# A change to a kernel

A Trainium2 kernel in raw Bass for eight cores. Each change is traced through the code before it is run; then its result is given, and at the end why.

## The inputs

From the reference program:

~~~python
kernel_name = 'mk_dlrm_tower_d1_rec_r8_9563c3'
~~~

The reference program's inputs, by name, type and shape, before any split over the cores:

~~~text
dense_ctx: float32 [2048, 16]
ids: int32 [2048, 39]
tbl_0: float32 [125000, 16]
tbl_1: float32 [125000, 16]
tbl_2: float32 [1250, 16]
tbl_3: float32 [12500, 16]
tbl_4: float32 [12500, 16]
tbl_5: float32 [12500, 16]
tbl_6: float32 [1000, 16]
tbl_7: float32 [125000, 16]
tbl_8: float32 [12500, 16]
tbl_9: float32 [125000, 16]
tbl_10: float32 [1250, 16]
tbl_11: float32 [1250, 16]
tbl_12: float32 [125000, 16]
tbl_13: float32 [1250, 16]
tbl_14: float32 [12500, 16]
tbl_15: float32 [125000, 16]
tbl_16: float32 [1000, 16]
tbl_17: float32 [125000, 16]
tbl_18: float32 [1250, 16]
tbl_19: float32 [125000, 16]
tbl_20: float32 [125000, 16]
tbl_21: float32 [1000, 16]
tbl_22: float32 [1250, 16]
tbl_23: float32 [12500, 16]
tbl_24: float32 [12500, 16]
tbl_25: float32 [1250, 16]
tbl_26: float32 [12500, 16]
tbl_27: float32 [1250, 16]
tbl_28: float32 [1250, 16]
tbl_29: float32 [1000, 16]
tbl_30: float32 [1250, 16]
tbl_31: float32 [125000, 16]
tbl_32: float32 [1250, 16]
tbl_33: float32 [12500, 16]
tbl_34: float32 [1250, 16]
tbl_35: float32 [1000, 16]
tbl_36: float32 [1250, 16]
tbl_37: float32 [1250, 16]
tbl_38: float32 [125000, 16]
W_top1: float32 [272, 512]
b_top1: float32 [512]
W_top2: float32 [512, 256]
b_top2: float32 [256]
W_top3: float32 [256, 1]
L0_rec_w0: float32 [39, 39, 128]
L0_rec_w1: float32 [39, 64, 128]
L0_rec_w2: float32 [39, 64, 128]
L0_rec_b0: float32 [128]
L0_rec_b1: float32 [128]
L0_rec_b2: float32 [128]
~~~

## The kernel

This version passes the check below.

~~~python
from collections import namedtuple
from contextlib import ExitStack
import concourse.bass as bass
from concourse import mybir
F32 = mybir.dt.float32
F32R = mybir.dt.float32r
I32 = mybir.dt.int32
ALU = mybir.AluOpType
ACT = mybir.ActivationFunctionType
AX_X = mybir.AxisListType.X
CORES = 8
P = 128
FIELDS = 39
D = 16
S = 128
HALF = S // 2
ROWS = 256
CHUNKS = 16
CHUNK_ROWS = [ROWS // CHUNKS] * CHUNKS
ROW0 = [sum(CHUNK_ROWS[:c]) for c in range(CHUNKS)]
RW = CHUNK_ROWS[0]
W = RW * D
JT = 3
T0 = 7
ROWS0 = JT * FIELDS
LAST0 = (JT - 1) * FIELDS
PARTS0 = [range(0, 4), range(4, T0)]
XROWS = 64
TK = 20
GT = 5
PARTS = TK // GT
SPLIT = [3, 2, 3, 2]
MAX_SPLIT = max(SPLIT)
SPLITS = sum(SPLIT)
WHOLES = TK - SPLITS
SPLIT_TILES = [(layer, part * GT + at) for layer in (1, 2) for part in range(PARTS) for at in range(SPLIT[part])]
WHOLE_TILES = [(layer, part * GT + at) for layer in (1, 2) for part in range(PARTS) for at in range(SPLIT[part], GT)]
PRODS = 5
HIGHS = 5
LOWS = 5
AHEAD = 3
SLOTS = AHEAD * PARTS
LAG = 2
STEP = P // RW
LOOKUPS = -(-FIELDS // STEP)
N_LOOKUPS = CHUNKS * LOOKUPS
LOOKUP0 = [c * LOOKUPS for c in range(CHUNKS)]
AGAIN = -(-(JT * T0 - 1) // STEP)
GATHER_FIRST = 4
WARM = 16
Group = namedtuple("Group", "layer chunk part")
def lookups(c):
    return [(f0, min(STEP, FIELDS - f0)) for f0 in range(0, FIELDS, STEP)]
def sequence():
    order = [Group(0, 0, part) for part in range(len(PARTS0))]
    for c in range(CHUNKS):
        order += [Group(1, c, part) for part in range(PARTS)]
        if c + 1 < CHUNKS:
            order += [Group(0, c + 1, part) for part in range(len(PARTS0))]
        if c:
            order += [Group(2, c - 1, part) for part in range(PARTS)]
    return order + [Group(2, CHUNKS - 1, part) for part in range(PARTS)]
GROUPS = sequence()
INDEX = {g: n for n, g in enumerate(GROUPS)}
def first_of(layer, c):
    return INDEX[Group(layer, c, 0)]
def last_of(layer, c):
    return INDEX[Group(layer, c, (len(PARTS0) if layer == 0 else PARTS) - 1)]
SUBS = [n for n, g in enumerate(GROUPS) if g.layer]
SUB_OF = {n: s for s, n in enumerate(SUBS)}
def subs_until(n):
    return sum(m <= n for m in SUBS)
def tiles_in(g):
    return len(PARTS0[g.part]) if g.layer == 0 else GT
def split_at(layer, part):
    return (layer - 1) * SPLITS + sum(SPLIT[:part])
def whole_at(layer, part):
    return (layer - 1) * WHOLES + sum(GT - many for many in SPLIT[:part])
def build(nc, dense_t_in, ids, table, w0_fwd, w0_swp, w12, small, wt1, wt2, out):
    H1 = wt1.shape[1]
    H2 = wt2.shape[1]
    M1, M2 = H1 // P, H2 // P
    ctx = ExitStack()
    with ctx:
        def sb(name, shape, dt=F32):
            return ctx.enter_context(nc.sbuf_tensor(name, shape, dt))
        def bank(name):
            return ctx.enter_context(nc.psum_tensor(name, [P, 512], F32))
        def sem(name):
            return ctx.enter_context(nc.semaphore(name))
        x0_rows = nc.dram_tensor("x0_rows", (CHUNKS * XROWS * W,), F32, kind="Internal")
        w0_sb = sb("w0_sb", [P, T0, S])
        w_whole = sb("w_whole", [P, 2 * WHOLES, S])
        w_high = sb("w_high", [P, 2 * SPLITS, S], F32R)
        w_low = sb("w_low", [P, 2 * SPLITS, S], F32R)
        ids_sb = sb("ids_sb", [P, 2, N_LOOKUPS], I32)
        rows_sb = sb("rows_sb", [P, N_LOOKUPS], I32)
        emb = sb("emb", [P, N_LOOKUPS, D])
        pair0 = sb("pair0", [P, 2, T0, W])
        x0_three = sb("x0_three", [P, 2, W])
        xh = sb("xh", [P, SLOTS, GT, W])
        prod = sb("prod", [P, PRODS, GT, W])
        high = sb("high", [P, HIGHS, MAX_SPLIT, W], F32R)
        low = sb("low", [P, LOWS, MAX_SPLIT, W], F32R)
        direct01 = sb("direct01", [P, 2, W])
        direct2 = sb("direct2", [P, 2, W])
        sum01 = sb("sum01", [P, ROWS])
        sum2 = sb("sum2", [P, ROWS])
        small_sb = sb("small_sb", [P, small.shape[1]])
        dense_t = sb("dense_t", [D, ROWS])
        wt1_sb = sb("wt1_sb", [P, 2, H1])
        wt1d_sb = sb("wt1d_sb", [D, H1])
        wt2_sb = sb("wt2_sb", [P, M1, H2])
        h1 = sb("h1", [P, M1, ROWS])
        h2 = sb("h2", [P, M2, ROWS])
        y_sb = sb("y_sb", [1, ROWS])
        bias_sb = small_sb[:, 0:3]
        bt1_sb = small_sb[:, 3:3 + M1]
        bt2_sb = small_sb[:, 3 + M1:3 + M1 + M2]
        wt3_sb = small_sb[:, 3 + M1 + M2:3 + M1 + 2 * M2].unsqueeze(2)
        PIECES = 2
        stage = [xh[:, 2 * PARTS + i].rearrange("p t w -> p (t w)")[:, 0:SPLITS * S]
                 .rearrange("p (t s) -> p t s", s=S) for i in range(PIECES)]
        w0_swapped = prod[:, PRODS - 1].rearrange("p t w -> p (t w)")[:, 0:T0 * S].rearrange("p (t s) -> p t s", s=S)
        z0, z1, z2 = bank("z0"), bank("z1"), [bank("z2_even"), bank("z2_odd")]
        x0_ps = bank("x0_ps")
        xk1 = bank("xk1")
        xk2 = [bank("xk2_even"), bank("xk2_odd")]
        h1_ps = [b[:, 0:ROWS] for b in (z0, z1, xk1, x0_ps)]
        h2_ps = [b[:, 0:ROWS] for b in xk2]
        y_ps = z0[0:1, ROWS:2 * ROWS]
        s_ids = [sem(f"ids_loaded{i}") for i in range(2)]
        s_rows = sem("table_rows_ready")
        s_w0 = sem("w0_loaded")
        s_stage = [sem(f"w_stage_loaded{i}") for i in range(PIECES)]
        s_whole = sem("w_whole_loaded")
        s_small = sem("small_loaded")
        s_w0zero = sem("w0_zeroed")
        s_w0sum = sem("w0_summed")
        s_whigh = sem("w_high_ready")
        s_wlow = sem("w_low_ready")
        s_wzero = sem("w_whole_zeroed")
        s_gather = [sem(f"looked_up{c}") for c in range(CHUNKS)]
        s_x0 = [sem(f"x0_stored{i}") for i in range(2)]
        s_three = [sem(f"x0_three_loaded{i}") for i in range(2)]
        s_pair0 = [sem(f"pair0_loaded{i}") for i in range(2)]
        s_xh = [sem(f"xh_loaded{slot}") for slot in range(SLOTS)]
        s_x0ps = sem("x0_ps_ready")
        s_xk1 = sem("xk1_ready")
        s_xk2 = sem("xk2_ready")
        s_prod = sem("products_made")
        s_high = sem("highs_made")
        s_low = sem("lows_made")
        s_main = sem("groups_summed")
        s_lowsum = sem("lows_summed")
        s_z = [sem(f"z{layer}_read") for layer in range(3)]
        s_red01 = sem("direct01_reduced")
        s_red2 = sem("direct2_reduced")
        s_top = sem("top_weights_loaded")
        s_h1 = sem("h1_products")
        s_h1a = sem("h1_ready")
        s_h2 = sem("h2_products")
        s_h2a = sem("h2_ready")
        s_y = sem("y_products")
        s_ya = sem("y_ready")
        s_out = sem("out_stored")
        block = ctx.enter_context(nc.Block())
        def x0_at(c, field):
            return (c * XROWS + field) * W
        def xh_slot(c, part):
            return (c * PARTS + part) % SLOTS
        def xh_loads(c):
            return 2 * 16 * (c // AHEAD + 1)
        def z_of(layer, c):
            return (z0, z1, z2[c % 2])[layer][:, 0:W]
        def prod_tiles(n):
            g = GROUPS[n]
            return prod[0:ROWS0 if g.layer == 0 else P, n % PRODS, 0:tiles_in(g), :]
        def prod_sub(s):
            many = SPLIT[GROUPS[SUBS[s]].part]
            return prod[:, SUBS[s] % PRODS, 0:many, :]
        def high_sub(s):
            return high[:, s % HIGHS, 0:SPLIT[GROUPS[SUBS[s]].part], :]
        def low_sub(s):
            return low[:, s % LOWS, 0:SPLIT[GROUPS[SUBS[s]].part], :]
        def piece(i):
            return slice(i * SPLITS, (i + 1) * SPLITS)
        @block.sync
        def _(sp):
            for i, some in enumerate((slice(0, LOOKUPS), slice(LOOKUPS, N_LOOKUPS))):
                sp.dma_start(ids_sb[:, :, some], ids[:, :, some]).then_inc(s_ids[i], 16)
            def store_x0(c):
                sp.wait_ge(s_gather[c], 16 * LOOKUPS)
                full, used = LOOKUPS - 1, RW * lookups(c)[-1][1]
                for field, n0, n1, rows in ((0, 0, full, P), (0, full, LOOKUPS, used), (FIELDS, 0, AGAIN, P)):
                    sp.dma_start(bass.AP(x0_rows, x0_at(c, field) + n0 * P * D, [[D, rows], [P * D, n1 - n0], [1, D]]),
                                 emb[0:rows, LOOKUP0[c] + n0:LOOKUP0[c] + n1, :]).then_inc(s_x0[c % 2], 16)
            def wait_stored(c):
                sp.wait_ge(s_x0[c % 2], 16 * 3 * (c // 2 + 1))
            def load_pair0(c):
                wait_stored(c)
                if c >= 2:
                    sp.wait_ge(s_prod, last_of(0, c - 2) + 1)
                    sp.wait_ge(s_x0ps, c - 1)
                for j in range(JT):
                    sp.dma_start(x0_three[j * FIELDS:(j + 1) * FIELDS, c % 2, :],
                                 bass.AP(x0_rows, x0_at(c, 0), [[W, FIELDS], [1, W]])).then_inc(s_three[c % 2], 16)
                for j in range(JT):
                    sp.dma_start(pair0[j * FIELDS:(j + 1) * FIELDS, c % 2],
                                 bass.AP(x0_rows, x0_at(c, j * T0), [[W, FIELDS], [1, T0 * W]])
                                 ).then_inc(s_pair0[c % 2], 16)
            def load_xh(c, part):
                slot = xh_slot(c, part)
                for lo, field in ((0, 2 * part), (HALF, 2 * part + 1)):
                    sp.dma_start(xh[lo:lo + HALF, slot],
                                 bass.AP(x0_rows, x0_at(c, field * GT), [[0, HALF], [1, GT * W]])
                                 ).then_inc(s_xh[slot], 16)
            store_x0(0)
            for c in range(AHEAD):
                load_pair0(c)
                store_x0(c + 1)
                if c == AHEAD - 1:
                    sp.wait_ge(s_wlow, PIECES)
                for part in range(PARTS):
                    load_xh(c, part)
            sp.dma_start(wt1_sb[:], wt1[0:2 * P, :].rearrange("(k p) m -> p k m", p=P)).then_inc(s_top, 16)
            sp.dma_start(wt1d_sb[:], wt1[2 * P:2 * P + D, :]).then_inc(s_top, 16)
            sp.dma_start(wt2_sb[:], wt2.rearrange("(k p) m -> p k m", p=P)).then_inc(s_top, 16)
            for c in range(3, CHUNKS):
                load_pair0(c)
                if c + 1 < CHUNKS:
                    store_x0(c + 1)
                for part in range(PARTS):
                    sp.wait_ge(s_prod, INDEX[Group(2, c - AHEAD, part)] + 1)
                    load_xh(c, part)
            sp.wait_ge(s_ya, 1)
            sp.dma_start(out.rearrange("b o -> o b"), y_sb[:]).then_inc(s_out, 16)
            sp.wait_ge(s_out, 16)
        @block.gpsimd
        def _(pool):
            def look_up(at):
                pool.indirect_dma_start(emb[:, at, :], None, table,
                                        bass.IndirectOffsetOnAxis(ap=rows_sb[:, at:at + 1], axis=0)
                                        ).then_inc(s_gather[at // LOOKUPS], 16)
            for i, some in enumerate((slice(0, LOOKUPS), slice(LOOKUPS, N_LOOKUPS))):
                pool.wait_ge(s_ids[i], 16)
                pool.tensor_tensor(rows_sb[:, some], ids_sb[:, 0, some], ids_sb[:, 1, some], ALU.add).then_inc(s_rows, 1)
                pool.wait_ge(s_rows, i + 1)
                for n in range(some.start, min(some.stop, GATHER_FIRST * LOOKUPS)):
                    look_up(n)
            at = GATHER_FIRST * LOOKUPS
            for s in range(len(SUBS)):
                pool.wait_ge(s_high, s + 1)
                if s >= LOWS:
                    pool.wait_ge(s_lowsum, s - LOWS + 1)
                pool.tensor_tensor(low_sub(s), prod_sub(s), high_sub(s).bitcast(F32), ALU.subtract).then_inc(s_low, 1)
                if at < N_LOOKUPS and s % (2 * PARTS) < LOOKUPS:
                    look_up(at)
                    at += 1
        @block.scalar
        def _(act):
            act.dma_start(w0_sb[0:ROWS0], w0_fwd).then_inc(s_w0, 16)
            act.dma_start(w0_swapped[0:ROWS0], w0_swp).then_inc(s_w0, 16)
            act.wait_ge(s_x0[0], 16 * 3)
            for i in range(PIECES):
                act.dma_start(stage[i], w12[:, piece(i), :]).then_inc(s_stage[i], 16)
            act.dma_start(small_sb[:], small).then_inc(s_small, 16)
            act.dma_start(dense_t[:], dense_t_in).then_inc(s_small, 16)
            act.dma_start(w_whole[:], w12[:, 2 * SPLITS:2 * TK, :]).then_inc(s_whole, 16)
            for i in range(PIECES):
                act.wait_ge(s_stage[i], 16)
                act.activation(w_high[:, piece(i), :], stage[i], ACT.Copy).then_inc(s_whigh, 1)
            act.wait_ge(s_small, 2 * 16)
            def relu(dst, layer, c, lo, hi):
                return act.activation(dst, z_of(layer, c)[lo:hi], ACT.Relu, bias=bias_sb[lo:hi, layer:layer + 1])
            def copy_x0(c):
                act.wait_ge(s_three[c % 2], 16 * JT * (c // 2 + 1))
                if c:
                    act.wait_ge(s_prod, last_of(0, c - 1) + 1)
                act.activation(x0_ps[0:ROWS0, 0:W], x0_three[0:ROWS0, c % 2, :], ACT.Copy).then_inc(s_x0ps, 1)
            def activate0(c):
                act.wait_ge(s_main, last_of(0, c) + 1)
                if c:
                    act.wait_ge(s_prod, last_of(1, c - 1) + 1)
                relu(xk1[0:HALF, 0:W], 0, c, 0, HALF)
                relu(xk1[HALF:S, 0:W], 0, c, 0, HALF).then_inc(s_xk1, 1)
                if c >= 2:
                    act.wait_ge(s_red01, c - 1)
                relu(direct01[0:HALF, c % 2, :], 0, c, HALF, S).then_inc(s_z[0], 1)
            def activate1(c):
                act.wait_ge(s_lowsum, subs_until(last_of(1, c)))
                if c >= 2:
                    act.wait_ge(s_prod, last_of(2, c - 2) + 1)
                relu(xk2[c % 2][0:HALF, 0:W], 1, c, 0, HALF)
                relu(xk2[c % 2][HALF:S, 0:W], 1, c, 0, HALF).then_inc(s_xk2, 1)
                relu(direct01[HALF:S, c % 2, :], 1, c, HALF, S).then_inc(s_z[1], 1)
            def activate2(c):
                act.wait_ge(s_lowsum, subs_until(last_of(2, c)))
                if c >= 2:
                    act.wait_ge(s_red2, c - 1)
                relu(direct2[:, c % 2, :], 2, c, 0, S).then_inc(s_z[2], 1)
            copy_x0(0)
            for n, g in enumerate(GROUPS):
                if g.layer:
                    s = SUB_OF[n]
                    act.wait_ge(s_prod, n + 1)
                    if s >= HIGHS:
                        act.wait_ge(s_main, SUBS[s - HIGHS] + 1)
                        act.wait_ge(s_low, s - HIGHS + 1)
                    act.activation(high_sub(s), prod_sub(s), ACT.Copy).then_inc(s_high, 1)
                for c in range(CHUNKS):
                    if c and n == first_of(0, c) - 3:
                        copy_x0(c)
                    if n == min(last_of(0, c) + LAG, first_of(1, c) - 1):
                        activate0(c)
                    if n == min(last_of(1, c) + LAG + 2, first_of(2, c) - 1):
                        activate1(c)
                    if n == min(last_of(2, c) + LAG + 2, len(GROUPS) - 1):
                        activate2(c)
            for m in range(M1):
                act.wait_ge(s_h1, m + 1)
                act.activation(h1[:, m, :], h1_ps[m], ACT.Relu, bias=bt1_sb[:, m:m + 1]).then_inc(s_h1a, 1)
            for m in range(M2):
                act.wait_ge(s_h2, m + 1)
                act.activation(h2[:, m, :], h2_ps[m], ACT.Relu, bias=bt2_sb[:, m:m + 1]).then_inc(s_h2a, 1)
            act.wait_ge(s_y, 1)
            act.activation(y_sb[:], y_ps, ACT.Copy).then_inc(s_ya, 1)
        @block.vector
        def _(dve):
            dve.wait_ge(s_w0, 32)
            dve.memset(w0_swapped[0:FIELDS, 0, :], 0.0).then_inc(s_w0zero, 1)
            dve.wait_ge(s_w0zero, 1)
            dve.tensor_tensor(w0_sb[0:ROWS0], w0_sb[0:ROWS0], w0_swapped[0:ROWS0], ALU.add).then_inc(s_w0sum, 1)
            for i in range(PIECES):
                dve.wait_ge(s_whigh, i + 1)
                dve.tensor_tensor(w_low[:, piece(i), :], stage[i], w_high[:, piece(i), :].bitcast(F32),
                                  ALU.subtract).then_inc(s_wlow, 1)
            dve.wait_ge(s_whole, 16)
            for layer in (1, 2):
                dve.memset(w_whole[HALF:P, layer * WHOLES - 1, :], 0.0).then_inc(s_wzero, 1)
            dve.wait_ge(s_w0sum, 1)
            def multiply(n):
                g = GROUPS[n]
                many = tiles_in(g)
                if g.layer == 0:
                    dve.wait_ge(s_pair0[g.chunk % 2], 16 * JT * (g.chunk // 2 + 1))
                    dve.wait_ge(s_x0ps, g.chunk + 1)
                    tiles = PARTS0[g.part]
                    rows, one = ROWS0, pair0[0:ROWS0, g.chunk % 2, tiles[0]:tiles[0] + many, :]
                    other = x0_ps[0:ROWS0, 0:W]
                else:
                    slot = xh_slot(g.chunk, g.part)
                    rows, one = P, xh[:, slot]
                    dve.wait_ge(s_xh[slot], xh_loads(g.chunk))
                    dve.wait_ge((None, s_xk1, s_xk2)[g.layer], g.chunk + 1)
                    other = (None, xk1, xk2[g.chunk % 2])[g.layer][:, 0:W]
                if n >= PRODS:
                    dve.wait_ge(s_main, n - PRODS + 1)
                    if subs_until(n - PRODS):
                        dve.wait_ge(s_low, subs_until(n - PRODS))
                dve.tensor_tensor(prod_tiles(n), one, other.unsqueeze(1).broadcast_to([rows, many, W]),
                                  ALU.mult).then_inc(s_prod, 1)
            def reduce01(c):
                dve.wait_ge(s_z[0], c + 1)
                dve.wait_ge(s_z[1], c + 1)
                dve.tensor_reduce(sum01[:, ROW0[c]:ROW0[c] + RW],
                                  direct01[:, c % 2, :].rearrange("s (b d) -> s b d", d=D), AX_X, ALU.add
                                  ).then_inc(s_red01, 1)
            def reduce2(c):
                dve.wait_ge(s_z[2], c + 1)
                dve.tensor_reduce(sum2[:, ROW0[c]:ROW0[c] + RW],
                                  direct2[:, c % 2, :].rearrange("s (b d) -> s b d", d=D), AX_X, ALU.add
                                  ).then_inc(s_red2, 1)
            for n in range(len(GROUPS)):
                multiply(n)
                for c in range(CHUNKS):
                    if n == min(last_of(1, c) + LAG + 5, len(GROUPS) - 1):
                        reduce01(c)
                    if n == min(last_of(2, c) + LAG + 5, len(GROUPS) - 1):
                        reduce2(c)
        @block.tensor
        def _(pe):
            def sum_main(n):
                g = GROUPS[n]
                acc = z_of(g.layer, g.chunk)
                first = g.part == 0
                free = g.chunk - 1 if g.layer == 2 else g.chunk
                if first and free > 0:
                    pe.wait_ge(s_z[g.layer], free)
                pe.wait_ge(s_prod, n + 1)
                if g.layer == 0:
                    for at, t in enumerate(PARTS0[g.part]):
                        rows = LAST0 if t == T0 - 1 else ROWS0
                        mm = pe.matmul(acc, w0_sb[0:rows, t, :], prod_tiles(n)[0:rows, at, :],
                                       start=first, stop=t == T0 - 1)
                        first = False
                    mm.then_inc(s_main, 1)
                    return
                many = GT - SPLIT[g.part]
                if g.layer == 1 and g.chunk == 0 and first:
                    pe.wait_ge(s_wzero, 2)
                    pe.wait_ge(s_wlow, PIECES)
                for at in range(many):
                    pe.matmul(acc, w_whole[:, whole_at(g.layer, g.part) + at, :],
                              prod_tiles(n)[:, SPLIT[g.part] + at, :], start=first, stop=False)
                    first = False
                s = SUB_OF[n]
                pe.wait_ge(s_high, s + 1)
                for at in range(SPLIT[g.part]):
                    for w in (w_high, w_low):
                        mm = pe.matmul(acc, w[:, split_at(g.layer, g.part) + at, :], high_sub(s)[:, at, :],
                                       start=False, stop=False)
                mm.then_inc(s_main, 1)
            def sum_lows(n):
                g = GROUPS[n]
                if g.layer == 0:
                    return
                s = SUB_OF[n]
                pe.wait_ge(s_low, s + 1)
                for at in range(SPLIT[g.part]):
                    mm = pe.matmul(z_of(g.layer, g.chunk), w_high[:, split_at(g.layer, g.part) + at, :],
                                   low_sub(s)[:, at, :], start=False,
                                   stop=g.part == PARTS - 1 and at == SPLIT[g.part] - 1)
                mm.then_inc(s_lowsum, 1)
            def mlp_dense():
                pe.wait_ge(s_small, 2 * 16)
                pe.wait_ge(s_top, 3 * 16)
                pe.wait_ge(s_z[0], CHUNKS)
                pe.wait_ge(s_z[1], CHUNKS)
                for m in range(M1):
                    pe.matmul(h1_ps[m], wt1d_sb[:, m * P:(m + 1) * P], dense_t[:], start=True, stop=False)
            pe.wait_ge(s_x0[0], 16 * 3)
            pe.wait_ge(s_whigh, 1)
            for _ in range(WARM):
                pe.matmul(z1[:], w_high[:, 0, :], w_high[:, 0:4, :], start=True, stop=True)
            pe.wait_ge(s_w0sum, 1)
            for n, g in enumerate(GROUPS):
                if n == first_of(2, CHUNKS - 1):
                    for late in range(n - LAG, n):
                        sum_lows(late)
                    mlp_dense()
                sum_main(n)
                if n >= LAG and not first_of(2, CHUNKS - 1) <= n < first_of(2, CHUNKS - 1) + LAG:
                    sum_lows(n - LAG)
            for late in range(len(GROUPS) - LAG, len(GROUPS)):
                sum_lows(late)
            pe.wait_ge(s_red01, CHUNKS)
            for m in range(M1):
                pe.matmul(h1_ps[m], wt1_sb[:, 0, m * P:(m + 1) * P], sum01[:], start=False, stop=False)
            pe.wait_ge(s_red2, CHUNKS)
            for m in range(M1):
                cols = slice(m * P, (m + 1) * P)
                pe.matmul(h1_ps[m], wt1_sb[:, 1, cols], sum2[:], start=False, stop=True).then_inc(s_h1, 1)
            for m in range(M2):
                for k in range(M1):
                    pe.wait_ge(s_h1a, k + 1)
                    mm = pe.matmul(h2_ps[m], wt2_sb[:, k, m * P:(m + 1) * P], h1[:, k, :],
                                   start=k == 0, stop=k == M1 - 1)
                mm.then_inc(s_h2, 1)
            for k in range(M2):
                pe.wait_ge(s_h2a, k + 1)
                mm = pe.matmul(y_ps, wt3_sb[:, k, :], h2[:, k, :], start=k == 0, stop=k == M2 - 1)
            mm.then_inc(s_y, 1)
def kernel(**inputs):
    import numpy as np
    import concourse.bacc as bacc
    from concourse.bass_utils import run_bass_kernel_spmd
    inputs = {name: np.ascontiguousarray(a) for name, a in inputs.items()}
    tables = [inputs[f"tbl_{f}"] for f in range(FIELDS)]
    starts = np.cumsum([0] + [t.shape[0] for t in tables[:-1]])
    batch_row = np.zeros((P, N_LOOKUPS), np.int64)
    field = np.zeros((P, N_LOOKUPS), np.int64)
    for c in range(CHUNKS):
        for n, (f0, many) in enumerate(lookups(c)):
            p = np.arange(P) % (CHUNK_ROWS[c] * many)
            batch_row[:, LOOKUP0[c] + n] = ROW0[c] + p % CHUNK_ROWS[c]
            field[:, LOOKUP0[c] + n] = f0 + p // CHUNK_ROWS[c]
    i = np.arange(ROWS0)
    t = np.arange(T0)
    here = np.broadcast_to((i % FIELDS)[:, None], (ROWS0, T0))
    there = (here + T0 * (i // FIELDS)[:, None] + t[None, :]) % FIELDS
    w0 = inputs["L0_rec_w0"]
    h = 2 * GT * (np.arange(TK) // GT) + np.arange(TK) % GT + GT * (np.arange(P) // HALF)[:, None]
    tile_row = np.minimum(h, FIELDS - 1) * HALF + np.arange(P)[:, None] % HALF
    tiles = {layer: inputs[f"L0_rec_w{layer}"].reshape(FIELDS * HALF, S)[tile_row] for layer in (1, 2)}
    w12 = np.stack([tiles[layer][:, t] for layer, t in SPLIT_TILES + WHOLE_TILES], axis=1)
    offsets = starts[field].astype(inputs["ids"].dtype)
    shared = {
        "table": np.concatenate(tables, axis=0),
        "w0_fwd": np.ascontiguousarray(w0[here, there]),
        "w0_swp": np.ascontiguousarray(w0[there, here]),
        "w12": np.ascontiguousarray(w12),
        "small": np.ascontiguousarray(np.concatenate([inputs[name].reshape(-1, P) for name in (
            "L0_rec_b0", "L0_rec_b1", "L0_rec_b2", "b_top1", "b_top2", "W_top3")]).T),
        **{name: inputs[name] for name in ("W_top1", "W_top2")},
    }
    maps = []
    for core in range(CORES):
        own = slice(core * ROWS, (core + 1) * ROWS)
        maps.append({"dense_t": np.ascontiguousarray(inputs["dense_ctx"][own].T),
                     "ids": np.stack([inputs["ids"][own][batch_row, field], offsets], axis=1), **shared})
    nc = bacc.Bacc("TRN2", target_bir_lowering=False, num_devices=CORES)
    aps = [nc.dram_tensor(f"in_{name}_dram", a.shape, mybir.dt.from_np(a.dtype), kind="ExternalInput").ap()
           for name, a in maps[0].items()]
    out = nc.dram_tensor("out_0_dram", (ROWS, 1), F32, kind="ExternalOutput").ap()
    build(nc, *aps, out)
    r = run_bass_kernel_spmd(nc, [{f"in_{name}_dram": a for name, a in m.items()} for m in maps],
                             core_ids=list(range(CORES)))
    return np.concatenate([r.results[core]["out_0_dram"] for core in range(CORES)], axis=0)
~~~

## The check

Each version is built for the chip and then run in the instruction-level simulator with its race detector on. The run must end, and the outputs must be finite and agree with the reference within bounds. A version can fail by a data race, a semaphore race, a deadlock, NaN or inf, wrong values, a read of memory that it has not written, or a refusal by the build. The simulator fills memory that was never written with NaN and refuses most reads of bytes that still belong to an earlier tile.

## Change 1, to the kernel above

~~~diff
--- before.py
+++ after.py
@@ -39,6 +39,7 @@
 HIGHS = 5
 LOWS = 5
 AHEAD = 3
+FILLS = PARTS * GT // 2
 SLOTS = AHEAD * PARTS
 LAG = 2
 STEP = P // RW
@@ -46,18 +47,25 @@
 N_LOOKUPS = CHUNKS * LOOKUPS
 LOOKUP0 = [c * LOOKUPS for c in range(CHUNKS)]
 AGAIN = -(-(JT * T0 - 1) // STEP)
-GATHER_FIRST = 4
-WARM = 16
+GATHER_FIRST = 3
+WARM = 3
+TOP_AT = 9
 Group = namedtuple("Group", "layer chunk part")
 def lookups(c):
     return [(f0, min(STEP, FIELDS - f0)) for f0 in range(0, FIELDS, STEP)]
+SEL0 = STEP * LOOKUPS
+SEL_W = HALF + FIELDS + SEL0
+PICK_W = FIELDS + (JT - 1) * T0 + T0 - 1
+PAIRED = HALF + FIELDS
 def sequence():
     order = [Group(0, 0, part) for part in range(len(PARTS0))]
     for c in range(CHUNKS):
         order += [Group(1, c, part) for part in range(PARTS)]
         if c + 1 < CHUNKS:
             order += [Group(0, c + 1, part) for part in range(len(PARTS0))]
-        if c:
+        if c == 0:
+            order += [Group(2, 0, part) for part in range(PARTS)]
+        if c > 1:
             order += [Group(2, c - 1, part) for part in range(PARTS)]
     return order + [Group(2, CHUNKS - 1, part) for part in range(PARTS)]
 GROUPS = sequence()
@@ -76,7 +84,7 @@
     return (layer - 1) * SPLITS + sum(SPLIT[:part])
 def whole_at(layer, part):
     return (layer - 1) * WHOLES + sum(GT - many for many in SPLIT[:part])
-def build(nc, dense_t_in, ids, table, w0_fwd, w0_swp, w12, small, wt1, wt2, out):
+def build(nc, dense_t_in, ids, table, sel, w0_fwd, w0_swp, w12, small, wt1, wt2, out):
     H1 = wt1.shape[1]
     H2 = wt2.shape[1]
     M1, M2 = H1 // P, H2 // P
@@ -111,9 +119,12 @@
         wt1_sb = sb("wt1_sb", [P, 2, H1])
         wt1d_sb = sb("wt1d_sb", [D, H1])
         wt2_sb = sb("wt2_sb", [P, M1, H2])
-        h1 = sb("h1", [P, M1, ROWS])
-        h2 = sb("h2", [P, M2, ROWS])
-        y_sb = sb("y_sb", [1, ROWS])
+        sel_sb = sb("sel_sb", [P, SEL_W + PICK_W + RW])
+        x0_two = sb("x0_two", [PAIRED, W], F32R)
+        h1 = pair0[:, 0, 0:M1, :]
+        h2 = pair0[:, 0, M1:M1 + M2, :]
+        y_sb = pair0[0:1, 1, 0, :]
+        own_row = sel_sb[:, SEL_W + PICK_W:]
         bias_sb = small_sb[:, 0:3]
         bt1_sb = small_sb[:, 3:3 + M1]
         bt2_sb = small_sb[:, 3 + M1:3 + M1 + M2]
@@ -121,11 +132,18 @@
         PIECES = 2
         stage = [xh[:, 2 * PARTS + i].rearrange("p t w -> p (t w)")[:, 0:SPLITS * S]
                  .rearrange("p (t s) -> p t s", s=S) for i in range(PIECES)]
+        placed = xh[:, PARTS]
+        picks = low[0:PAIRED].rearrange("p s t w -> p (s t w)")
+        pick_xh, pick_pair = picks[:, 0:TK * P], picks[:, TK * P:TK * P + (T0 + 1) * ROWS0]
         w0_swapped = prod[:, PRODS - 1].rearrange("p t w -> p (t w)")[:, 0:T0 * S].rearrange("p (t s) -> p t s", s=S)
-        z0, z1, z2 = bank("z0"), bank("z1"), [bank("z2_even"), bank("z2_odd")]
-        x0_ps = bank("x0_ps")
-        xk1 = bank("xk1")
-        xk2 = [bank("xk2_even"), bank("xk2_odd")]
+        z0, z1, x0_ps, xk1 = bank("z0"), bank("z1"), bank("x0_ps"), bank("xk1")
+        late = ctx.enter_context(nc.psum_tensor("z2_xk2", [P, 4 * 512], F32))
+        z2 = [late[:, i * 512:(i + 1) * 512] for i in range(2)]
+        xk2 = [late[:, i * 512:(i + 1) * 512] for i in range(2, 4)]
+        fill_ps = [b[:, 0:2 * W] for b in (x0_ps, z1, xk1, z2[0], z2[1], xk2[0], xk2[1])]
+        FILL_BANK = [0, 1, 2, 3, 4, 5, 6, 0, 3, 4]
+        FIRST_FILLS = 3
+        first_pairs = late[0:ROWS0, 0:T0 * W].rearrange("p (t w) -> p t w", w=W)
         h1_ps = [b[:, 0:ROWS] for b in (z0, z1, xk1, x0_ps)]
         h2_ps = [b[:, 0:ROWS] for b in xk2]
         y_ps = z0[0:1, ROWS:2 * ROWS]
@@ -133,7 +151,19 @@
         s_rows = sem("table_rows_ready")
         s_w0 = sem("w0_loaded")
         s_stage = [sem(f"w_stage_loaded{i}") for i in range(PIECES)]
-        s_whole = sem("w_whole_loaded")
+        s_whole = [sem(f"w_whole_loaded{layer}") for layer in (1, 2)]
+        s_sel = sem("sel_loaded")
+        s_pick = sem("pair_picks_ready")
+        s_pickxh = sem("xh_picks_ready")
+        s_gather0 = [sem(f"looked_up0_{n}") for n in range(LOOKUPS)]
+        s_placed = sem("lookups_placed")
+        s_x0col = sem("x0_columns")
+        s_x0high = sem("x0_high_ready")
+        s_x0low = sem("x0_low_ready")
+        s_spread = sem("first_pairs_spread")
+        s_three0 = sem("first_x0_three_ready")
+        s_fillps = sem("xh_spread")
+        s_fill = sem("xh_filled")
         s_small = sem("small_loaded")
         s_w0zero = sem("w0_zeroed")
         s_w0sum = sem("w0_summed")
@@ -170,7 +200,9 @@
         def xh_slot(c, part):
             return (c * PARTS + part) % SLOTS
         def xh_loads(c):
-            return 2 * 16 * (c // AHEAD + 1)
+            return 2 * 16 * (c // AHEAD + (c % AHEAD > 0))
+        def loads_of(c):
+            return (c + 1) // 2
         def z_of(layer, c):
             return (z0, z1, z2[c % 2])[layer][:, 0:W]
         def prod_tiles(n):
@@ -189,6 +221,16 @@
         def _(sp):
             for i, some in enumerate((slice(0, LOOKUPS), slice(LOOKUPS, N_LOOKUPS))):
                 sp.dma_start(ids_sb[:, :, some], ids[:, :, some]).then_inc(s_ids[i], 16)
+            sp.wait_ge(s_ids[0], 16)
+            sp.dma_start(w0_sb[0:ROWS0], w0_fwd).then_inc(s_w0, 16)
+            sp.dma_start(w0_swapped[0:ROWS0], w0_swp).then_inc(s_w0, 16)
+            for n in range(LOOKUPS):
+                sp.wait_ge(s_gather0[n], 16)
+            for i in range(PIECES):
+                sp.dma_start(stage[i], w12[:, piece(i), :]).then_inc(s_stage[i], 16)
+                sp.dma_start(w_whole[:, i * WHOLES:(i + 1) * WHOLES, :],
+                             w12[:, 2 * SPLITS + i * WHOLES:2 * SPLITS + (i + 1) * WHOLES, :]
+                             ).then_inc(s_whole[i], 16)
             def store_x0(c):
                 sp.wait_ge(s_gather[c], 16 * LOOKUPS)
                 full, used = LOOKUPS - 1, RW * lookups(c)[-1][1]
@@ -196,12 +238,13 @@
                     sp.dma_start(bass.AP(x0_rows, x0_at(c, field) + n0 * P * D, [[D, rows], [P * D, n1 - n0], [1, D]]),
                                  emb[0:rows, LOOKUP0[c] + n0:LOOKUP0[c] + n1, :]).then_inc(s_x0[c % 2], 16)
             def wait_stored(c):
-                sp.wait_ge(s_x0[c % 2], 16 * 3 * (c // 2 + 1))
+                sp.wait_ge(s_x0[c % 2], 16 * 3 * loads_of(c))
             def load_pair0(c):
                 wait_stored(c)
                 if c >= 2:
                     sp.wait_ge(s_prod, last_of(0, c - 2) + 1)
-                    sp.wait_ge(s_x0ps, c - 1)
+                    if c > 2:
+                        sp.wait_ge(s_x0ps, c - 2)
                 for j in range(JT):
                     sp.dma_start(x0_three[j * FIELDS:(j + 1) * FIELDS, c % 2, :],
                                  bass.AP(x0_rows, x0_at(c, 0), [[W, FIELDS], [1, W]])).then_inc(s_three[c % 2], 16)
@@ -215,17 +258,15 @@
                     sp.dma_start(xh[lo:lo + HALF, slot],
                                  bass.AP(x0_rows, x0_at(c, field * GT), [[0, HALF], [1, GT * W]])
                                  ).then_inc(s_xh[slot], 16)
-            store_x0(0)
-            for c in range(AHEAD):
+            store_x0(1)
+            for c in range(1, AHEAD):
                 load_pair0(c)
                 store_x0(c + 1)
+                sp.wait_ge(s_x0col, 1)
                 if c == AHEAD - 1:
                     sp.wait_ge(s_wlow, PIECES)
                 for part in range(PARTS):
                     load_xh(c, part)
-            sp.dma_start(wt1_sb[:], wt1[0:2 * P, :].rearrange("(k p) m -> p k m", p=P)).then_inc(s_top, 16)
-            sp.dma_start(wt1d_sb[:], wt1[2 * P:2 * P + D, :]).then_inc(s_top, 16)
-            sp.dma_start(wt2_sb[:], wt2.rearrange("(k p) m -> p k m", p=P)).then_inc(s_top, 16)
             for c in range(3, CHUNKS):
                 load_pair0(c)
                 if c + 1 < CHUNKS:
@@ -233,15 +274,19 @@
                 for part in range(PARTS):
                     sp.wait_ge(s_prod, INDEX[Group(2, c - AHEAD, part)] + 1)
                     load_xh(c, part)
+                if c == TOP_AT:
+                    sp.dma_start(wt1_sb[:], wt1[0:2 * P, :].rearrange("(k p) m -> p k m", p=P)).then_inc(s_top, 16)
+                    sp.dma_start(wt1d_sb[:], wt1[2 * P:2 * P + D, :]).then_inc(s_top, 16)
+                    sp.dma_start(wt2_sb[:], wt2.rearrange("(k p) m -> p k m", p=P)).then_inc(s_top, 16)
             sp.wait_ge(s_ya, 1)
-            sp.dma_start(out.rearrange("b o -> o b"), y_sb[:]).then_inc(s_out, 16)
+            sp.dma_start(out.rearrange("b o -> o b"), y_sb).then_inc(s_out, 16)
             sp.wait_ge(s_out, 16)
         @block.gpsimd
         def _(pool):
             def look_up(at):
                 pool.indirect_dma_start(emb[:, at, :], None, table,
                                         bass.IndirectOffsetOnAxis(ap=rows_sb[:, at:at + 1], axis=0)
-                                        ).then_inc(s_gather[at // LOOKUPS], 16)
+                                        ).then_inc(s_gather[at // LOOKUPS] if at >= LOOKUPS else s_gather0[at], 16)
             for i, some in enumerate((slice(0, LOOKUPS), slice(LOOKUPS, N_LOOKUPS))):
                 pool.wait_ge(s_ids[i], 16)
                 pool.tensor_tensor(rows_sb[:, some], ids_sb[:, 0, some], ids_sb[:, 1, some], ALU.add).then_inc(s_rows, 1)
@@ -251,6 +296,8 @@
             at = GATHER_FIRST * LOOKUPS
             for s in range(len(SUBS)):
                 pool.wait_ge(s_high, s + 1)
+                if s == 0:
+                    pool.wait_ge(s_fillps, FILLS)
                 if s >= LOWS:
                     pool.wait_ge(s_lowsum, s - LOWS + 1)
                 pool.tensor_tensor(low_sub(s), prod_sub(s), high_sub(s).bitcast(F32), ALU.subtract).then_inc(s_low, 1)
@@ -259,24 +306,40 @@
                     at += 1
         @block.scalar
         def _(act):
-            act.dma_start(w0_sb[0:ROWS0], w0_fwd).then_inc(s_w0, 16)
-            act.dma_start(w0_swapped[0:ROWS0], w0_swp).then_inc(s_w0, 16)
-            act.wait_ge(s_x0[0], 16 * 3)
-            for i in range(PIECES):
-                act.dma_start(stage[i], w12[:, piece(i), :]).then_inc(s_stage[i], 16)
+            act.dma_start(sel_sb[:], sel).then_inc(s_sel, 16)
             act.dma_start(small_sb[:], small).then_inc(s_small, 16)
             act.dma_start(dense_t[:], dense_t_in).then_inc(s_small, 16)
-            act.dma_start(w_whole[:], w12[:, 2 * SPLITS:2 * TK, :]).then_inc(s_whole, 16)
-            for i in range(PIECES):
+            act.wait_ge(s_sel, 16)
+            def pick_from(first, pattern):
+                return bass.AP(sel_sb, SEL_W + first, [[SEL_W + PICK_W + RW, PAIRED]] + pattern)
+            act.activation(pick_pair[:, 0:ROWS0].rearrange("p (j f) -> p j f", f=FIELDS),
+                           pick_from(0, [[0, JT], [1, FIELDS]]), ACT.Copy).then_inc(s_pick, 1)
+            act.activation(pick_pair[:, ROWS0:].rearrange("p (t j f) -> p t j f", j=JT, f=FIELDS),
+                           pick_from(0, [[1, T0], [T0, JT], [1, FIELDS]]), ACT.Copy).then_inc(s_pick, 1)
+            for part in range(PARTS):
+                act.activation(pick_xh[:, part * GT * P:(part + 1) * GT * P]
+                               .rearrange("p (t h k) -> p t h k", h=2, k=HALF),
+                               pick_from(2 * part * GT, [[1, GT], [GT, 2], [0, HALF]]), ACT.Copy).then_inc(s_pickxh, 1)
+            def fill(i):
+                act.wait_ge(s_fillps, i + 1)
+                act.activation(xh[:, 0:PARTS].rearrange("p s t w -> p (s t w)")[:, 2 * i * W:2 * (i + 1) * W],
+                               fill_ps[FILL_BANK[i]], ACT.Copy).then_inc(s_fill, 1)
+            def split_weights(i):
                 act.wait_ge(s_stage[i], 16)
                 act.activation(w_high[:, piece(i), :], stage[i], ACT.Copy).then_inc(s_whigh, 1)
+            act.wait_ge(s_x0col, 1)
+            act.activation(x0_two[:], z1[0:PAIRED, 0:W], ACT.Copy).then_inc(s_x0high, 1)
+            act.wait_ge(s_spread, 1)
+            act.activation(x0_three[0:ROWS0, 0, :], x0_ps[0:ROWS0, 0:W], ACT.Copy).then_inc(s_three0, 1)
+            for i in range(FIRST_FILLS):
+                fill(i)
+            split_weights(0)
             act.wait_ge(s_small, 2 * 16)
             def relu(dst, layer, c, lo, hi):
                 return act.activation(dst, z_of(layer, c)[lo:hi], ACT.Relu, bias=bias_sb[lo:hi, layer:layer + 1])
             def copy_x0(c):
-                act.wait_ge(s_three[c % 2], 16 * JT * (c // 2 + 1))
-                if c:
-                    act.wait_ge(s_prod, last_of(0, c - 1) + 1)
+                act.wait_ge(s_three[c % 2], 16 * JT * loads_of(c))
+                act.wait_ge(s_prod, last_of(0, c - 1) + 1)
                 act.activation(x0_ps[0:ROWS0, 0:W], x0_three[0:ROWS0, c % 2, :], ACT.Copy).then_inc(s_x0ps, 1)
             def activate0(c):
                 act.wait_ge(s_main, last_of(0, c) + 1)
@@ -299,7 +362,6 @@
                 if c >= 2:
                     act.wait_ge(s_red2, c - 1)
                 relu(direct2[:, c % 2, :], 2, c, 0, S).then_inc(s_z[2], 1)
-            copy_x0(0)
             for n, g in enumerate(GROUPS):
                 if g.layer:
                     s = SUB_OF[n]
@@ -309,10 +371,15 @@
                         act.wait_ge(s_low, s - HIGHS + 1)
                     act.activation(high_sub(s), prod_sub(s), ACT.Copy).then_inc(s_high, 1)
                 for c in range(CHUNKS):
-                    if c and n == first_of(0, c) - 3:
+                    if c and n == first_of(0, c) - (3 if c > 1 else 1):
                         copy_x0(c)
                     if n == min(last_of(0, c) + LAG, first_of(1, c) - 1):
                         activate0(c)
+                        if c == 0:
+                            for i in range(FIRST_FILLS, FILLS):
+                                fill(i)
+                    if c == 0 and n == last_of(1, 0):
+                        split_weights(1)
                     if n == min(last_of(1, c) + LAG + 2, first_of(2, c) - 1):
                         activate1(c)
                     if n == min(last_of(2, c) + LAG + 2, len(GROUPS) - 1):
@@ -324,34 +391,56 @@
                 act.wait_ge(s_h2, m + 1)
                 act.activation(h2[:, m, :], h2_ps[m], ACT.Relu, bias=bt2_sb[:, m:m + 1]).then_inc(s_h2a, 1)
             act.wait_ge(s_y, 1)
-            act.activation(y_sb[:], y_ps, ACT.Copy).then_inc(s_ya, 1)
+            act.activation(y_sb, y_ps, ACT.Copy).then_inc(s_ya, 1)
         @block.vector
         def _(dve):
+            def place(n):
+                rows = P if n < LOOKUPS - 1 else RW * lookups(0)[-1][1]
+                dve.wait_ge(s_gather0[n], 16)
+                dve.tensor_tensor(placed[0:rows, n, :].rearrange("p (b d) -> p b d", d=D),
+                                  emb[0:rows, n, :].unsqueeze(1).broadcast_to([rows, RW, D]),
+                                  own_row[0:rows].unsqueeze(2).broadcast_to([rows, RW, D]), ALU.mult
+                                  ).then_inc(s_placed, 1)
+            def low_weights(i):
+                dve.wait_ge(s_whigh, i + 1)
+                dve.tensor_tensor(w_low[:, piece(i), :], stage[i], w_high[:, piece(i), :].bitcast(F32),
+                                  ALU.subtract).then_inc(s_wlow, 1)
+                dve.wait_ge(s_whole[i], 16)
+                dve.memset(w_whole[HALF:P, (i + 1) * WHOLES - 1, :], 0.0).then_inc(s_wzero, 1)
+            dve.wait_ge(s_sel, 16)
+            for n in range(LOOKUPS - 1):
+                place(n)
             dve.wait_ge(s_w0, 32)
             dve.memset(w0_swapped[0:FIELDS, 0, :], 0.0).then_inc(s_w0zero, 1)
             dve.wait_ge(s_w0zero, 1)
             dve.tensor_tensor(w0_sb[0:ROWS0], w0_sb[0:ROWS0], w0_swapped[0:ROWS0], ALU.add).then_inc(s_w0sum, 1)
-            for i in range(PIECES):
-                dve.wait_ge(s_whigh, i + 1)
-                dve.tensor_tensor(w_low[:, piece(i), :], stage[i], w_high[:, piece(i), :].bitcast(F32),
-                                  ALU.subtract).then_inc(s_wlow, 1)
-            dve.wait_ge(s_whole, 16)
-            for layer in (1, 2):
-                dve.memset(w_whole[HALF:P, layer * WHOLES - 1, :], 0.0).then_inc(s_wzero, 1)
+            place(LOOKUPS - 1)
+            dve.wait_ge(s_x0high, 1)
+            dve.tensor_tensor(x0_two[HALF:PAIRED], z1[HALF:PAIRED, 0:W], x0_two[HALF:PAIRED].bitcast(F32),
+                              ALU.subtract).then_inc(s_x0low, 1)
             dve.wait_ge(s_w0sum, 1)
             def multiply(n):
                 g = GROUPS[n]
                 many = tiles_in(g)
-                if g.layer == 0:
-                    dve.wait_ge(s_pair0[g.chunk % 2], 16 * JT * (g.chunk // 2 + 1))
-                    dve.wait_ge(s_x0ps, g.chunk + 1)
+                if g.layer == 0 and g.chunk == 0:
+                    dve.wait_ge(s_spread, 2 + g.part)
+                    dve.wait_ge(s_three0, 1)
+                    tiles = PARTS0[g.part]
+                    rows, one = ROWS0, first_pairs[:, tiles[0]:tiles[0] + many, :]
+                    other = x0_three[0:ROWS0, 0, :]
+                elif g.layer == 0:
+                    dve.wait_ge(s_pair0[g.chunk % 2], 16 * JT * loads_of(g.chunk))
+                    dve.wait_ge(s_x0ps, g.chunk)
                     tiles = PARTS0[g.part]
                     rows, one = ROWS0, pair0[0:ROWS0, g.chunk % 2, tiles[0]:tiles[0] + many, :]
                     other = x0_ps[0:ROWS0, 0:W]
                 else:
                     slot = xh_slot(g.chunk, g.part)
                     rows, one = P, xh[:, slot]
-                    dve.wait_ge(s_xh[slot], xh_loads(g.chunk))
+                    if g.chunk:
+                        dve.wait_ge(s_xh[slot], xh_loads(g.chunk))
+                    else:
+                        dve.wait_ge(s_fill, -(-GT * (g.part + 1) // 2))
                     dve.wait_ge((None, s_xk1, s_xk2)[g.layer], g.chunk + 1)
                     other = (None, xk1, xk2[g.chunk % 2])[g.layer][:, 0:W]
                 if n >= PRODS:
@@ -373,6 +462,10 @@
                                   ).then_inc(s_red2, 1)
             for n in range(len(GROUPS)):
                 multiply(n)
+                if n == last_of(0, 0):
+                    low_weights(0)
+                if n == last_of(1, 0):
+                    low_weights(1)
                 for c in range(CHUNKS):
                     if n == min(last_of(1, c) + LAG + 5, len(GROUPS) - 1):
                         reduce01(c)
@@ -397,9 +490,9 @@
                     mm.then_inc(s_main, 1)
                     return
                 many = GT - SPLIT[g.part]
-                if g.layer == 1 and g.chunk == 0 and first:
-                    pe.wait_ge(s_wzero, 2)
-                    pe.wait_ge(s_wlow, PIECES)
+                if g.chunk == 0 and first:
+                    pe.wait_ge(s_wzero, g.layer)
+                    pe.wait_ge(s_wlow, g.layer)
                 for at in range(many):
                     pe.matmul(acc, w_whole[:, whole_at(g.layer, g.part) + at, :],
                               prod_tiles(n)[:, SPLIT[g.part] + at, :], start=first, stop=False)
@@ -429,17 +522,48 @@
                 pe.wait_ge(s_z[1], CHUNKS)
                 for m in range(M1):
                     pe.matmul(h1_ps[m], wt1d_sb[:, m * P:(m + 1) * P], dense_t[:], start=True, stop=False)
-            pe.wait_ge(s_x0[0], 16 * 3)
-            pe.wait_ge(s_whigh, 1)
-            for _ in range(WARM):
-                pe.matmul(z1[:], w_high[:, 0, :], w_high[:, 0:4, :], start=True, stop=True)
+            def spread(dst, picked):
+                return pe.matmul(dst, picked, x0_two[:], start=True, stop=True)
+            def fill(i):
+                for at in range(2):
+                    t = 2 * i + at
+                    mm = spread(fill_ps[FILL_BANK[i]][:, at * W:(at + 1) * W], pick_xh[:, t * P:(t + 1) * P])
+                mm.then_inc(s_fillps, 1)
+            pe.wait_ge(s_pick, 2)
+            for n in range(LOOKUPS):
+                for _ in range(WARM):
+                    pe.matmul(xk1[0:ROWS0], pick_pair[:, 0:ROWS0], pick_pair[:, 0:512], start=True, stop=True)
+                pe.wait_ge(s_placed, n + 1)
+                rows = P if n < LOOKUPS - 1 else RW * lookups(0)[-1][1]
+                mm = pe.matmul(z1[0:PAIRED, 0:W], sel_sb[0:rows, SEL0 - n * STEP:SEL0 - n * STEP + PAIRED],
+                               placed[0:rows, n, :], start=n == 0, stop=n == LOOKUPS - 1)
+            mm.then_inc(s_x0col, 1)
+            pe.wait_ge(s_x0low, 1)
+            spread(x0_ps[0:ROWS0, 0:W], pick_pair[:, 0:ROWS0]).then_inc(s_spread, 1)
+            for tiles in PARTS0:
+                for t in tiles:
+                    mm = spread(first_pairs[:, t, :], pick_pair[:, (t + 1) * ROWS0:(t + 2) * ROWS0])
+                mm.then_inc(s_spread, 1)
+            pe.wait_ge(s_pickxh, PARTS)
+            for i in range(FIRST_FILLS):
+                if FILL_BANK[i] == 0:
+                    pe.wait_ge(s_three0, 1)
+                fill(i)
             pe.wait_ge(s_w0sum, 1)
+            for part in range(len(PARTS0)):
+                sum_main(part)
+                for i in range(FIRST_FILLS + 2 * part, FIRST_FILLS + 2 * (part + 1)):
+                    fill(i)
+            for i in range(FIRST_FILLS + 2 * len(PARTS0), FILLS):
+                pe.wait_ge(s_fill, FILL_BANK.index(FILL_BANK[i]) + 1)
+                fill(i)
             for n, g in enumerate(GROUPS):
                 if n == first_of(2, CHUNKS - 1):
                     for late in range(n - LAG, n):
                         sum_lows(late)
                     mlp_dense()
-                sum_main(n)
+                if n > last_of(0, 0):
+                    sum_main(n)
                 if n >= LAG and not first_of(2, CHUNKS - 1) <= n < first_of(2, CHUNKS - 1) + LAG:
                     sum_lows(n - LAG)
             for late in range(len(GROUPS) - LAG, len(GROUPS)):
@@ -485,8 +609,17 @@
     tiles = {layer: inputs[f"L0_rec_w{layer}"].reshape(FIELDS * HALF, S)[tile_row] for layer in (1, 2)}
     w12 = np.stack([tiles[layer][:, t] for layer, t in SPLIT_TILES + WHOLE_TILES], axis=1)
     offsets = starts[field].astype(inputs["ids"].dtype)
+    sel = np.zeros((P, SEL_W + PICK_W + RW), np.float32)
+    at = np.arange(P) // RW
+    sel[np.arange(P), SEL0 + at] = 1
+    sel[np.arange(P), SEL0 + HALF + at] = 1
+    for first in (0, HALF):
+        for col in range(PICK_W):
+            sel[first + col % FIELDS, SEL_W + col] = 1
+    sel[np.arange(P), SEL_W + PICK_W + np.arange(P) % RW] = 1
     shared = {
         "table": np.concatenate(tables, axis=0),
+        "sel": sel,
         "w0_fwd": np.ascontiguousarray(w0[here, there]),
         "w0_swp": np.ascontiguousarray(w0[there, here]),
         "w12": np.ascontiguousarray(w12),
~~~

### Trace

1. Hunks in order.
- Constants: `FILLS` = 10, `GATHER_FIRST` 4→3, `WARM` 16→3, `TOP_AT` = 9, `SEL0` = 40, `SEL_W` = 143, `PICK_W` = 59, `PAIRED` = 103; `sequence` moves layer 2 of chunk 0 ahead.
- Buffers: new `sel_sb` and `x0_two`; `h1`, `h2`, `y_sb` alias `pair0`; `placed` is xh slot 4; `picks` alias `low`; one four-bank PSUM tensor `late` holds z2 and xk2.
- New semaphores; `xh_loads` and `loads_of` recounted.
- SP: weight loads move here, chunk 0 is neither stored nor reloaded, top weights load at c == 9.
- Pool: one extra wait, `s_gather0`.
- ACT: picks, fills, split weights. DVE: `place`, low part, chunk 0 multiply. PE: selection, spreads, fills. Host: `sel`.

2. Order and names. Groups: n=0,1 (0,0); 2–5 (1,0); 6,7 (0,1); 8–11 (2,0); 12–15 (1,1); 16,17 (0,2); 18–21 (1,2); 22,23 (0,3); 24–27 (2,1). At c=15 (2,14) follows, and the return adds (2,15), so each group appears once. `for late in range` is local to PE's function, while `late[...]` views are made outside it. The host dict order dense_t, ids, table, sel, w0_fwd matches `build`.

3. Space. PSUM: 4 banks plus 4 is 8. SBUF adds 872+1024 bytes and drops h1, h2, y_sb, of (M1+M2+1)·1024, so it does not grow. M1≤4 and M2≤2 from the bank lists, so `pair0[:, 0, M1:M1+M2]` fits T0=7, with W = ROWS = 256.

4. Selection values. Does `sel` yield x0? Stationary columns 40−8n … +103: n=0 gives 40..142, n=4 gives 8..110. Row p has ones at 40+p//16 and 104+p//16, so outputs are j = 8n+p//16 and 64 more: fields 0..38 and 64..102. For n=4, rows = 16·7 = 112, so only written rows are read. `placed` masks batch p%16, so the column is b·16+d, as in x0_rows. Rows 39..63 of z1 become zeros, not unwritten data.

5. Picks. AP row step 218 is the width of `sel_sb`. The pair pattern t+7j+f reaches 6+14+38 = 58 < 59, field by mod 39, matching the DRAM wraparound load. The xh pattern reaches 30+4+5 = 39, field 0, whose weight row the memset zeroes. Size: 2560+936 = 3496 ≤ 5·3·256 = 3840. Pool overwrites `low` only after `pool.wait_ge(s_fillps, FILLS)`, behind every pick reader, because matmuls complete in program order per the Trainium skill's TensorE page.

6. Rounding. ACT writes rounded x0 to all 103 rows of `x0_two`; DVE then replaces rows 64.. with z1 minus it, after `dve.wait_ge(s_x0high, 1)`. Picks carry ones in both halves, so a spread adds high and low. DVE takes one PSUM input and one SBUF input, both from partition 64. PE's `s_x0low` wait covers the ACT write transitively. Both matmul operands are F32R and written as F32R. A stationary width of 117 is new for this dtype; the Trainium skill does not say it is refused.

7. PSUM banks at start. Pairs t=0..3 lie in z2[0], z2[1]; 4..6 in xk2. The DVE read spans two banks, which the Trainium skill's advanced-details page allows on trn2. While DVE reads part 0, PE writes only xk2, x0_ps, z1, xk1. Do fills overwrite live pairs? Fills 3,4 follow `sum_main(0)`, which waits s_prod≥1; fills 5,6 follow `sum_main(1)`, s_prod≥2. Fill 0 into x0_ps waits s_three0. Fill 1 into z1 follows s_x0low. Fills 7,8,9 wait s_fill≥1,4,5, the previous reads of their banks. Two starts in one bank clear bits only; nothing accumulates there.

8. Handing banks back. z1 is restarted by sum_main(2), needing s_prod≥3, whose multiply waits s_fill≥3, so fill 1 is read. xk1 and xk2 are written by ACT after its own fill reads, in strict FIFO. z2[0] restarts at n=8, after multiply(5) waited s_fill≥10. Later, `copy_x0(1)` writes x0_ps at ACT n=5, after fill 7.

9. Startup cycle? ACT split_weights(0) waits stage 0, loaded by SP after the gathers. activate0(0) at n=1 waits s_main≥2, which PE reaches before waiting on s_fill≥4. ACT then does fills 3..9. DVE low_weights(0) waits s_whigh≥1, already issued before activate0. At n=5, ACT split_weights(1) follows s_prod≥6; DVE low_weights(1) follows multiply(5). PE layer 1 needs one piece, layer 2 needs two. Closed.

10. Refill counts. `xh_loads`: c=1,2,3 → 32, c=4,5,6 → 64, since chunk 0 has no DMA. `loads_of`: 1,2→1; 3,4→2. `s_x0ps` is c after copy_x0(c), and load_pair0(c) waits c−2. For c=2 the s_prod≥2 wait covers x0_three slot 0. xh slot 4 is reused after s_x0col; slots 8,9 after s_wlow≥2. Slots 0–3 are reloaded after the (2,0) products.

11. Does GATHER_FIRST=3 close a loop? store_x0(3) needs s=0..4, up to n=8, which needs only pair0(1) and fills. store_x0(4) needs s=12, n=18, needing xh(2), already issued. For c≥4, store_x0(c+1) needs s=8(c−2)+4, group (1,c−1), whose xh was issued a trip earlier. The last lookup, chunk 15, falls at s=100, below 128. copy_x0(3) at n=19 and copy_x0(5) at n=39 find their loads issued.

12. Middle activations. activate1(0) at n=7 waits s_lowsum≥4: PE does sum_lows(5) at n=7, fed by copy_x0(1). activate1(1) at n=19 needs 12 lows, reached at PE n=17. activate0(3) at n=25 needs reduce01(1), DVE n=22, fed by ACT n=19. No cycle.

13. End. h1 writes follow s_h1, behind s_red2≥16, after all pair0 reads; y_sb likewise. Top weights signal s_top three times. w0_swapped in prod slot 4 is read before multiply(4), behind s_w0sum.

14. Forecast. No fault was met. The riskiest access is the reuse of late banks by fills, closed by `pe.wait_ge(s_prod, n + 1)` and `pe.wait_ge(s_fill, FILL_BANK.index(FILL_BANK[i]) + 1)`. Some doubt remains over builder rules for odd F32R widths. The version is expected to pass.

Verdict before the run: it passes the check (chance of passing: 82 in 100).

### Result

The version failed with a data race.

~~~text
RaceCondition: Single-core race (core 0)
WRITE(xk1) without proper synchronization with prior op READ(xk1) which is Activation instruction #14, but this WRITE is only synchronized with Activation instructions through #11.
Prior Instruction I-1088 : ACT Activation wait:S[xh_spread]>=3 out=[dt.float32@xh_set+1024:[[15360, 128], [1, 512]]] in=[dt.float32@xk1_set:[[512, 128], [1, 512]], 0, 1, 0] func=ActivationFunctionType.Copy  update:S[xh_filled]++1
Current Instruction I-1093 : ACT Activation wait:S[groups_summed]>=2 out=[dt.float32@xk1_set:[[512, 64], [1, 256]]] in=[dt.float32@z0_set:[[512, 64], [1, 256]], dt.float32@small_sb_set:[[11, 64], [1, 1]], 1, 0] func=ActivationFunctionType.Relu 
~~~

## Trying a fix

Activation #14 is the third start-up fill: three DMAs, six picks, `x0_two` and `x0_three` precede the three fills. It reads all of `xk1`. The refused WRITE is the first relu of `activate0(0)`, on the same engine. Its wait `s_main` >= 2 leads back through the products to `s_three0`, hence through #11, but to no fill. Queue order, on which step 8 rests, is not completion. The change's `FILL_BANK` brings `xk1` in as a source. A repair can make `activate0(0)` wait for `FIRST_FILLS` counts of `s_fill`; the wait belongs before its first write. The other reused banks need none: at n=5 `s_prod` >= 6 implies `s_fill` >= 10 through `multiply(5)`, before `copy_x0(1)` writes `x0_ps` and `activate1` writes `xk2`.

~~~diff
--- before.py
+++ after.py
@@ -344,4 +344,6 @@
             def activate0(c):
                 act.wait_ge(s_main, last_of(0, c) + 1)
+                if c == 0:
+                    act.wait_ge(s_fill, FIRST_FILLS)
                 if c:
                     act.wait_ge(s_prod, last_of(1, c - 1) + 1)
~~~

The third count of `s_fill` comes with the completion of the fill that reads `xk1`, so both relus are then ordered after it. All three fills are issued before `activate0(0)` and the remaining fills after it, so the wait cannot deadlock and a later increment is ordered behind it. No buffer or count changes. What remains is a second fault after this point; recounting the bank, slot and load waits found none. Chance of passing: 88 in 100.

The patched version passed the check.

The run confirms that the patched version passes the check; it was not run on a chip. The wait cures the fault: it supplies the missing completion order for the `xk1` rewrite. Its count of 3 covers exactly the fills issued before it, the last of which is the read at fault. The printed code shows no further place to mend.

## Why change 1 failed

The message shows the rule: on ACT, program order does not count as completion; a wait or an explicit drain must supply it. In the first passing kernel no ACT read of `xk1` preceded this write, so the guard `if c:` could skip the only other wait at c == 0.

On a chip (not run) harm is unlikely: the Trainium skill's ScalarE and PSUM pages give a strict FIFO and about 93 ns of overlap between ACTIVATEs, while `split_weights(0)`, 1280 elements per partition, runs between the two. The checker objects all the same.

The trace in hindsight. Step 8 went wrong: "xk1 and xk2 are written by ACT after its own fill reads, in strict FIFO." It took issue order on ACT for completion order without looking for a wait. The first ACT wait that implies fill 2 is `act.wait_ge(s_fillps, i + 1)` in fill 8, since PE waits `s_fill` ≥ 4 before its matmuls of fill 8. That comes after the relu, in the fills that follow `activate0(0)` at n=1.

The other ACT writes that steps 8 and 12 place at n=5 and n=7 are sound, but by a chain of waits and not by the FIFO. Step 14 then named the reuse of the `late` banks by fills as the riskiest access and left out ACT's rewrite of `xk1`. The patched version adds the one wait that was missing.

To carry over. When a change makes ACT read a buffer, such as a PSUM bank, that ACT later writes, look for a wait, or a chain of waits, that proves the read complete; the queue order of ACT is not accepted by this detector. Check any other engine that reads and later rewrites a buffer in the same way.
